# A change to a kernel

A Trainium2 kernel in raw Bass. Each change is traced through the code before it is run; then its result is given, and at the end why.

## The inputs

From the reference program:

~~~python
kernel_name = 'mk_xattn_ffn_d2_seqx_r4_6aefb0'
~~~

The reference program's inputs, by name, type and shape:

~~~text
x: float32 [8, 112, 256]
ctx_1024: float32 [8, 375, 256]
mask_SxS2_fk0: float32 [112, 375]
L0_xattn_w_q: float32 [256, 256]
L0_xattn_b_q: float32 [256]
L0_xattn_w_kv: float32 [256, 512]
L0_xattn_b_kv: float32 [512]
L0_xattn_w_out: float32 [256, 256]
L0_xattn_b_out: float32 [256]
L0_ffn_centroids: float32 [8, 256]
L0_ffn_Wp: float32 [256, 256]
L0_ffn_bp: float32 [256]
L0_ffn_W1: float32 [8, 256, 1024]
L0_ffn_b1: float32 [8, 1024]
L0_ffn_W2: float32 [8, 1024, 256]
L0_ffn_b2: float32 [8, 256]
L1_xattn_Wq: float32 [256, 256]
L1_xattn_Wkv: float32 [512, 256]
L1_xattn_Wout: float32 [256, 256]
L1_ffn_w1: float32 [1024, 256]
L1_ffn_conv_w: float32 [1024, 1, 3]
L1_ffn_conv_b: float32 [1024]
L1_ffn_w2: float32 [256, 1024]
~~~

## The kernel

This version passes the check below. Parts that the changes do not touch are left out, as marked.

~~~python
import concourse.bass as bass
from concourse import mybir
from contextlib import ExitStack
F32 = mybir.dt.float32
F32R = mybir.dt.float32r
BF16 = mybir.dt.bfloat16
I32 = mybir.dt.int32
U32 = mybir.dt.uint32
ALU = mybir.AluOpType
ACT = mybir.ActivationFunctionType
AX = mybir.AxisListType
B, S, D = 8, 112, 256
# ... lines 13 to 32 left out
def xattn_ffn_kernel(nc, x, ctx, mask, w_q0, b_q0, w_kv0, b_kv0, w_out0, b_out0, centroids, w_p, b_p,
# ... lines 34 to 39 left out
        return scope[-1].enter_context(nc.psum_tensor(name, list(shape), dt))
    phase_sems = []
    past_sems = []
    def sem(name):
        phase_sems.append(nc.alloc_semaphore(name))
        return phase_sems[-1]
    def begin_phase():
        if past_sems:
            nc.clear_and_free_semaphores(list(past_sems))
        past_sems.clear()
        past_sems.extend(phase_sems)
        phase_sems.clear()
    def end_phase():
        scope.pop()
    xn_rows = nc.dram_tensor("xn_rows", (T, D), F32)
    y_slots = nc.dram_tensor("y_slots", (NT * 128, D), F32)
    ct_dram = nc.dram_tensor("ct_dram", (B, 128, 2 * DC * SKP), F32)
    with main:
        x_sb = sb("x_sb", [S, B, D])
        ident = sb("ident", [128, 128])
        ones = sb("ones", [128, 128])
        xn = sb("xn", [S, B, D])
        w_ud = sb("w_ud", [128, 2 * D * FC])
        wu = w_ud[:, 0:FC * D].rearrange("p (c k) -> p c k", c=FC)
        wd = w_ud[:, FC * D:2 * FC * D].rearrange("p (c k) -> p c k", c=DC)
        wmean = sb("wmean", [128, 2])
        slot = sb("slot", [S, 2, B], U32)
        share = sb("share", [S, 2, B])
        wp_x = sb("wp_x", [128, DC, D + E])
        bp_x = sb("bp_x", [S, D + E])
        cen = sb("cen", [E, D])
        b1_nat = sb("b1_nat", [E * FC, 128])
        w_raw = sb("w_raw", [128, 4, DC, D])
        mask_sb = sb("mask_sb", [S, SK])
        w2_all = sb("w2_all", [128, E, FC * D])
        b1_t = sb("b1_t", [128, E, FC])
        cen_s = sb("cen_s", [E, 4])
        cen_c = sb("cen_c", [E, D])
        cen_t = sb("cen_t", [128, DC, E])
        cen_t2 = sb("cen_t2", [128, DC, E])
        cn = sb("rt_cn", [S, E])
        ncn1 = sb("rt_ncn1", [S, E])
        y_junk = sb("rt_y_junk", [S, D])
        nsq = sb("rt_nsq", [S, B])
        floor = sb("rt_floor", [S, B])
        root = sb("rt_root", [S, B])
        at = 0
        yx = w_ud[0:S, at:at + B * (D + E)].rearrange("p (b n) -> p b n", b=B)
        at += B * (D + E)
        y_xnt = w_ud[:, at:at + 4 * DC * S].rearrange("p (i c s) -> p i c s", i=4, c=DC)
        at += 4 * DC * S
        wp_t = w_ud[:, at:at + DC * D].rearrange("p (c d) -> p c d", c=DC)
        at += DC * D
        bp_t = w_ud[:, at:at + DC * S].rearrange("p (c s) -> p c s", c=DC)
        xn_kept = nc.alloc_semaphore("xn_kept")
        setup = ExitStack()
        scope.append(setup)
        with setup:
# ... lines 98 to 104 stand in the diff
                    nc.gpsimd.memset(ones[:], 1.0).then_inc(id_zero, 1)
# ... lines 106 to 111 stand in the diff
            n = [0]
            def bind(eng):
                def link(ins):
                    n[0] += 1
                    ins.then_inc(s, 1)
                    eng.wait_ge(s, n[0])
                return link
            return bind
        def load_w2(sp, e, done):
            sp.dma_start(w2_all[:, e].rearrange("p (c d) -> p c d", c=FC),
                         w_2[e].rearrange("(c p) d -> p c d", p=128)).then_inc(done, 16)
        def attention_layer(tag, scale, sources, transposed, x_from, bias_q, bias_kv, bias_out, mask):
            st = ExitStack()
            scope.append(st)
            with st:
                wr = sb(f"{tag}_wr", [128, 2, 4, DC, D], F32R)
                qz = sb(f"{tag}_qz", [128, 2, 2, DC, T], F32R)
                kp = sb(f"{tag}_kp", [128, 2, 2, DC, SKP], F32R)
                first = x_from is not None
                w2_flat = w2_all[:].rearrange("p e n -> p (e n)")
                lent_to = [2 * FC * D]
                def lent(rows, n):
                    lent_to[0] += n
                    return w2_flat[0:rows, lent_to[0] - n:lent_to[0]]
                if first:
                    ctx_sb = lent(KP, 3 * KC * D).rearrange("p (i c d) -> p i c d", i=3, c=KC)
                    ct_raw = sb(f"{tag}_ct_raw", [128, DC, SK])
                ct_bufs = 1 if first else 2
                ct_all = sb(f"{tag}_ct", [128, ct_bufs, 2, DC, SKP], F32R)
                vx = lent(KP, 2 * KC * H * 32).rearrange("p (i c h d) -> p i c h d", i=2, c=KC, h=H)
                es = lent(S, 2 * 4 * SKP).rearrange("p (i r n) -> p i r n", i=2, r=4)
                et = lent(KP, 2 * KC * 4 * S).rearrange("p (i c n) -> p i c n", i=2, c=KC)
                mx = sb(f"{tag}_mx", [S, 2, 4])
                shift = sb(f"{tag}_shift", [S, 2, 4])
                avs = lent(128, 2 * 4 * S).rearrange("p (i n) -> p i n", i=2)
                if first:
                    k_raw = sb(f"{tag}_k_raw", [128, DC, SKP])
                    ot_raw = sb(f"{tag}_ot_raw", [128, DC * S])
                else:
                    k_raw = lent(128, DC * SKP).rearrange("p (c n) -> p c n", c=DC)
                    ot_raw = lent(128, DC * S)
                rsum = sb(f"{tag}_rsum", [S, H])
                o_sb = sb(f"{tag}_o", [S, H, DH])
                ot = sb(f"{tag}_ot", [128, 2, DC * S], F32R)
                stats = sb(f"{tag}_stats", [S, B, 6])
                mv = sb(f"{tag}_mv", [S, B, 2])
                var = sb(f"{tag}_var", [S, B])
                power = sb(f"{tag}_power", [S, B])
                rstd = sb(f"{tag}_rstd", [S, B])
                tick = sb(f"{tag}_tick", [1, 4])
                side = sb(f"{tag}_side", [128, 2])
                if first:
                    xnt = sb(f"{tag}_xnt", [128, 2, DC, HALF], F32R)
                    qp = sb(f"{tag}_qp", [128, 2, DC, HALF], F32R)
                else:
                    xnt, qp = xh
                    back = w2_flat[0:S, 0:2 * B * D].rearrange("p (j b d) -> p j b d", j=2, b=B)
                if mask is None:
# ... lines 170 to 232 left out
                y_xt_out = sem(f"{tag}_y_xt_out")
                y_ps = sem(f"{tag}_y_ps")
                y_out = sem(f"{tag}_y_out")
                y_sq = sem(f"{tag}_y_sq")
                y_floor = sem(f"{tag}_y_floor")
                y_root = sem(f"{tag}_y_root")
                h_max = sem(f"{tag}_h_max")
                h_floor = sem(f"{tag}_h_floor")
                h_recip = sem(f"{tag}_h_recip")
                h_scale = sem(f"{tag}_h_scale")
                h_round = sem(f"{tag}_h_round")
                h_quant = sem(f"{tag}_h_quant")
                h_hi = sem(f"{tag}_h_hi")
                conv_in = sem(f"{tag}_conv_in")
                fw_out = sem(f"{tag}_fw_out")
                NQ = 4 * B
                keys0, values0 = [("k", 0, 0), ("k", 0, 1)], [("v", 0, 0), ("v", 0, 1)]
                queries0 = [("xt", 0, 0), ("xt", 0, 1), ("q", 0, 0), ("q", 0, 1)]
                if first:
                    order = [("ct", 0, 0), ("ct", 0, 1), ("bias",)] + queries0[:2] + keys0 + queries0[2:] + values0
                    order += [("bv",), ("bo",)]
                else:
                    order = [("wt", 1), ("wt", 0), ("wt", 2), ("wt", 3)] + [("fw", q) for q in range(3)] + keys0 + values0
                    order += [("fw", q) for q in range(3, 8)] + queries0
                    order += [("k", 1, 0), ("k", 1, 1), ("v", 1, 0), ("v", 1, 1)]
                late = 0 if first else 4
                ahead = 1 if first else 2
                parts = (0, 4, B) if first else (0, 3, 4, B)
                for t in range(-1, NQ + 4):
                    b, g = divmod(t, 4)
                    step = [("et", t, kc) for kc in range(KC)] + [("av", t - 1)]
                    step = [u for u in step if 0 <= u[1] < NQ]
                    work = [[("v", b + 1, 0)], [("avt", b - 1), ("k", b + 1, 0)], [("ot", b - 1), ("v", b + 1, 1), ("k", b + 1, 1)],
                            [("ct", b + 2, 0), ("ct", b + 2, 1), ("y", b - 1)]][g]
                    order += step + [u for u in work if 0 <= u[1] < B and (u[0] not in "kv" or u[1] >= ahead)]
                    order += {2: [("xt", 1, 0), ("xt", 1, 1)], 3: [("q", 1, 0)], 4: [("q", 1, 1)]}.get(t - late, [])
                    if first:
                        order += {14: [("wp",)], 15: [("cen",)], 18: [("fold",)]}.get(t, [])
                    else:
                        order += {24: [("h", 0)], 25: [("h", 1)]}.get(t, [])
                order = [u for u in order if first or u[0] != "ct"]
                place = {u: i for i, u in enumerate(order)}
                def bank(*unit):
                    return ring[place[unit] % 4]
                def wait_free(pe, *unit):
                    if place[unit] >= 4:
                        pe.wait_ge(ring_read[place[unit] % 4], place[unit] // 4)
                def wait_filled(eng, *unit):
                    eng.wait_ge(ring_filled[place[unit] % 4], place[unit] // 4 + 1)
                def wait_read(eng, *unit):
                    eng.wait_ge(ring_read[place[unit] % 4], place[unit] // 4 + 1)
                def is_filled(*unit):
                    return ring_filled[place[unit] % 4]
                def is_read(*unit):
                    return ring_read[place[unit] % 4]
                def columns(b):
                    return slice(b * S, (b + 1) * S)
                def head_sorted(t, e):
                    return t.rearrange("p (n e r d) -> p n e r d", e=2, r=4, d=DH)[:, :, e]
# ... lines 292 to 298 stand in the diff
                            sp.dma_start(ctx_sb[:, b % 3], ctx[b].rearrange("(c p) d -> p c d", p=KP))\
                                .then_inc(ctx_in[b % 3], 16)
                        def keep_context(b):
                            if b:
                                sp.wait_ge(ct_lo, 2 * b)
                            else:
                                wait_read(sp, "ct", 0, 0)
                                wait_read(sp, "ct", 0, 1)
                                sp.wait_ge(filled, 3)
                            sp.dma_start(ct_dram[b], ct_all[:, 0].rearrange("p i c n -> p (i c n)").bitcast(F32)).then_inc(ct_kept, 16)
                        def load_x(half):
                            bs = slice(4 * half, 4 * half + 4)
                            sp.dma_start(x_sb[:, bs], x_from.rearrange("b s d -> s b d")[:, bs]).then_inc(x_in[half], 16)
                        if first:
                            load_x(0)
                            load_ctx(0)
                            sp.dma_start(w_raw[:, 1], sources[1]).then_inc(w_in[1], 16)
                            sp.dma_start(b_row[:, 0:D], bias_q.rearrange("(o n) -> o n", o=1)).then_inc(b_in, 16)
                            sp.dma_start(b_row[:, D:3 * D], bias_kv.rearrange("(o n) -> o n", o=1)).then_inc(b_in, 16)
                            sp.dma_start(w_raw[:, 0], sources[0]).then_inc(w_in[0], 16)
                            for which in (2, 3):
                                sp.dma_start(w_raw[:, which], sources[which]).then_inc(w_in[which], 16)
                            load_x(1)
                            sp.dma_start(bo[:], bias_out.rearrange("(o n) -> o n", o=1)
                                         .broadcast_to([S, D])).then_inc(bo_in, 16)
                        if first:
                            load_ctx(1)
                            load_ctx(2)
                            sp.dma_start(wp_x[:, :, 0:D], w_p.rearrange("(c p) n -> p c n", p=128)).then_inc(small_in, 16)
                            sp.dma_start(bp_x[:, 0:D], b_p.rearrange("(o n) -> o n", o=1).broadcast_to([S, D]))\
                                .then_inc(small_in, 16)
                            sp.dma_start(cen[:], centroids).then_inc(small_in, 16)
                            sp.dma_start(b1_nat[:], b_1.rearrange("e (c p) -> (e c) p", p=128)).then_inc(small_in, 16)
                            for b in range(B):
                                if b == 2:
                                    for e in range(2):
                                        load_w2(sp, e, w2_first)
                                keep_context(b)
                                if b + 3 < B:
                                    load_ctx(b + 3)
                            for lo, hi in ((0, 4), (4, 7), (7, B)):
                                sp.wait_ge(y_normal, hi)
                                sp.dma_start(xn_rows.rearrange("(b s) d -> s b d", s=S)[:, lo:hi], xn[:, lo:hi]).then_inc(xn_kept, 16)
                            sp.wait_ge(w2_first, 32)
                            sp.wait_ge(ct_kept, 16 * B)
                            sp.wait_ge(small_in, 64)
                        else:
                            sp.dma_start(cw[:], conv_w.rearrange("(c p) o k -> p c (o k)", p=128)).then_inc(conv_in, 16)
                            sp.dma_start(cb[:], conv_b.rearrange("(c p) -> p c", p=128),
                                         allow_slow_non_contiguous=True).then_inc(conv_in, 16)
                            sp.wait_ge(conv_in, 32)
                    @block.gpsimd
                    def _(pool):
                        g_ = nc.gpsimd
                        def context(b, c):
                            wait_read(pool, "ct", b, c)
                            wait_filled(pool, "k", b - 1, 1)
                            wait_filled(pool, "v", b - 1, 1)
                            pool.wait_ge(ct_kept, 16 * b)
# ... lines 358 to 395 left out
                        def next_quantized(b):
# ... lines 397 to 399 left out
                            g_.tensor_scalar(xr[:, b], xr[:, b], NR, dq[:, 0, b:b + 1], ALU.subtract, ALU.mult).then_inc(h_quant, 1)
                        def norms(part, lo, hi):
# ... lines 402 to 404 left out
                            g_.tensor_tensor(root[:, lo:hi], floor[:, lo:hi], power[:, lo:hi], ALU.pow).then_inc(y_root, 1)
# ... lines 406 to 411 left out
                        def gather(b):
                            for j in range(2):
                                g_.indirect_dma_start(
                                    out=back[:, j, b], out_offset=None, in_=y_slots[:],
                                    in_offset=bass.IndirectOffsetOnAxis(ap=slot[:, j, b:b + 1], axis=0))\
                                    .then_inc(back_in[b], 16)
                        if not first:
                            load_turned(0)
                            for b in range(4):
                                gather(b)
                            load_turned(1)
                        g_.memset(power[:], -0.5).then_inc(filled, 1)
                        if first:
                            g_.memset(ct_all[:, 0, :, :, SK:SKP].bitcast(F32), 0.0).then_inc(filled, 1)
                            g_.memset(vx[:, :, :, :, DH:32], 1.0).then_inc(filled, 1)
                        pool.wait_ge(filled, 1)
                        deviation(0)
                        if not first:
                            deviation(1)
                            for b in range(4, B):
                                gather(b)
                        for t in range(-1, NQ + 4):
                            b, g = divmod(t, 4)
                            if t == late:
                                deviation(len(parts) - 2)
                            if g == 0 and 0 <= b and b + 2 < B and not first:
                                load_turned(b + 2)
                            if g == 1:
                                if ahead <= b + 1 < B:
                                    keys(b + 1, 0)
                                if b >= 1 and mask is None:
                                    biased(b - 1)
                            if g == 2:
                                if b >= 1:
                                    output(b - 1)
                                if ahead <= b + 1 < B:
                                    keys(b + 1, 1)
                            if g == 3 and b + 2 < B and first:
                                context(b + 2, 0)
                                context(b + 2, 1)
                            if g == 0 and b >= 2:
                                next_deviation(b - 2)
                                if not first:
                                    next_normal(b - 2)
                            if g == 2 and b >= 2 and not first:
                                next_quantized(b - 2)
                            if first and t == 13:
                                pool.wait_ge(cen_ss, 1)
                                g_.tensor_scalar(cen_s[:, 1:2], cen_s[:, 0:1], 1e-14, None, ALU.max).then_inc(cen_pow, 1)
                                pool.wait_ge(cen_pow, 1)
                                g_.tensor_tensor(cen_s[:, 3:4], cen_s[:, 1:2], power[0:E, 0:1], ALU.pow).then_inc(cen_pow, 1)
                                pool.wait_ge(cen_pow, 2)
                                g_.tensor_scalar(cen_s[:, 2:3], cen_s[:, 3:4], 0.95, 1.0, ALU.mult, ALU.min).then_inc(cen_pow, 1)
                            if first and t == 17:
                                pool.wait_ge(cen_turned, 1)
                                g_.tensor_tensor(cen_t2[:], cen_t[:], cen_t[:], ALU.mult).then_inc(cen_sq, 1)
                        if first:
                            next_deviation(B - 1)
# ... lines 470 to 475 stand in the diff
                        def weight(n, which):
                            if transposed:
                                wait_filled(act, "wt", which)
                                src = bank("wt", which)[:, 0:DC * D]
                            else:
                                act.wait_ge(w_in[which], 16)
                                src = w_raw[:, which].rearrange("p c d -> p (c d)")
                            dst = wr[:, 0, which].rearrange("p c d -> p (c d)")
                            if which < 2:
                                for e in range(2):
                                    a.activation(by_row_group(dst, e), head_sorted(src, e), ACT.Copy).then_inc(w_hi, 1)
                            else:
                                a.activation(dst, src, ACT.Copy).then_inc(w_hi, 2)
                        def context(b, c):
                            wait_filled(act, "ct", b, c)
                            if b == 0:
                                a.activation(ct_all[:, 0, 0, c, 0:SK], bank("ct", b, c)[:, 0:SK], ACT.Copy).then_inc(ct_first, 1)
                                return
                            if b >= 2:
                                act.wait_ge(ct_lo, 2 * (b - 2) + c + 1)
                            a.activation(ct_raw[:, c], bank("ct", b, c)[:, 0:SK], ACT.Copy).then_inc(is_read("ct", b, c), 1)
                        def keys(b, m):
                            wait_filled(act, "k", b, m)
                            src = bank("k", b, m)[:, 0:SKP]
                            if b > ahead:
                                act.wait_ge(k_lo, 2 * (b - 1 - ahead) + m + 1)
                            dst, done = (k_raw[:, m], is_read("k", b, m)) if b >= ahead else (kp[:, b, 0, m], k_first)
                            if mask is None:
                                a.activation(dst, src, ACT.Identity, bias=b_col[:, DC + m:DC + m + 1]).then_inc(done, 1)
                            else:
                                a.activation(dst, src, ACT.Copy).then_inc(done, 1)
                        def values(b, n):
                            wait_filled(act, "v", b, n)
                            if b >= 2:
                                wait_filled(act, "av", 4 * (b - 2) + 3)
                            chunks = (2, 1)[n]
                            dst = vx[:, b % 2, 2 * n:2 * n + chunks, :, 0:DH].rearrange("p c h d -> p (c h) d")
                            src = bank("v", b, n)[0:KP, 0:chunks * D].rearrange("p (h d) -> p h d", d=DH)
                            a.activation(dst, src, ACT.Copy).then_inc(is_read("v", b, n), 1)
                        def normal(half, c):
                            wait_filled(act, "xt", half, c)
                            if half:
                                wait_filled(act, "q", 0, 1)
                            a.activation(xnt[:, 0, c], bank("xt", half, c)[:, 0:HALF], ACT.Copy).then_inc(xt_hi, 1)
                        def queries(half, m):
                            wait_filled(act, "q", half, m)
                            src = bank("q", half, m)[:, 0:HALF]
                            if half:
                                act.wait_ge(qz_even, 2 * m + 2)
                                act.wait_ge(qz_odd, 2 * m + 2)
                            if mask is None:
                                a.activation(qp[:, 0, m], src, ACT.Identity, bias=b_col[:, m:m + 1]).then_inc(q_hi, 1)
                            else:
                                a.activation(qp[:, 0, m], src, ACT.Copy).then_inc(q_hi, 1)
                        def odd_heads(half, m):
                            act.wait_ge(side_out, 1)
                            cols = slice(half * HALF, (half + 1) * HALF)
                            act.wait_ge(q_hi, DC * half + m + 1)
# ... lines 534 to 696 left out
                    @block.vector
# ... lines 698 to 939 left out
                    @block.tensor
                    def _(pe):
# ... lines 942 to 1095 left out
                        def turned_h(c):
                            pe.wait_ge(h_quant, B // 2)
# ... lines 1098 to 1259 left out
        def experts_phase(next_weights):
            st = ExitStack()
            scope.append(st)
            with st:
# ... lines 1264 to 1283 left out
                end_tile = sb("rt_end_tile", [S, E])
                first_tile = sb("rt_first_tile", [S, E])
                at_slot = sb("rt_at_slot", [S, B, E])
                at_pair = sb("rt_at_pair", [S, 2, B, E])
                slot_f = sb("rt_slot_f", [S, 2, B])
                tile_f = sb("rt_tile_f", [S, 2 * B])
                place_f = sb("rt_place_f", [S, 2 * B])
                token_in = sb("rt_token_in", [S, 2 * B, 2, NT + 1], BF16)
                source = sb("rt_source", [128, NT], U32)
                tile_of_i = sb("rt_tile_of_i", [S, 2 * B, NT + 1], I32)
                row_of_i = sb("rt_row_of_i", [S, 2 * B, NT + 1], I32)
                past = sb("rt_past", [1, NT, E])
                expert_f = sb("rt_expert_f", [1, NT])
                expert = sb("rt_expert", [1, NT], I32)
                w1_s = sb("w1_s", [128, 3, DC, F])
                xg = sb("ex_xg", [128, 3, D])
                xg_t = sb("ex_xg_t", [128, 2, D])
                h_t = sb("ex_h_t", [128, 2, FC, 128])
                y_sb = sb("ex_y_sb", [128, 2, D])
                wsum = sb("wsum", [128, 2])
                wrec = sb("wrec", [128, 2])
                scratch = sb("ex_scratch", [S, 2, B, D])
                at_place = scratch[:, 0, 0:4].rearrange("p b d -> p (b d)").bitcast(BF16).rearrange("p (n i) -> p n i", i=128)
                n_of = 2 * B * (NT + 1)
                tail = scratch[:, 1, 4:B].rearrange("p b d -> p (b d)")
                tile_of = tail[:, 0:n_of].rearrange("p (n i) -> p n i", n=2 * B)
                in_tile = scratch[:, 0, 4:6].rearrange("p b d -> p (b d)")[:, 0:n_of].rearrange("p (n i) -> p n i", n=2 * B)
                row_of = tail[:, n_of:2 * n_of].rearrange("p (n i) -> p n i", n=2 * B)
                hb = [pb(f"ex_h{i}", (128, 1024)) for i in range(2)]
                yb = [pb(f"ex_y{i}") for i in range(2)]
                tb = [pb(f"ex_t{i}") for i in range(2)]
                w2_in = sem("ex_w2_in")
                b2_in = sem("ex_b2_in")
                flat_out = sem("ex_flat_out")
                counted = sem("ex_counted")
                consts_out = sem("ex_consts_out")
                pair_ready = sem("rt_pair_ready")
                root2_ready = sem("rt_root2_ready")
                chosen_out = sem("rt_chosen_out")
                rank_ps = sem("rt_rank_ps")
                place_out = sem("rt_place_out")
                source_ps = sem("rt_source_ps")
                source_out = sem("rt_source_out")
                slot_out = sem("rt_slot_out")
                expert_out = sem("rt_expert_out")
                w1_in = [sem(f"ex_w1_in{i}") for i in range(3)]
                xg_in = [sem(f"ex_xg_in{i}") for i in range(3)]
                xg_ps = sem("ex_xg_ps")
                xg_out = sem("ex_xg_out")
                b1_out = sem("ex_b1_out")
                h_ps = sem("ex_h_ps")
                h_out = sem("ex_h_out")
                e_ps = sem("ex_e_ps")
                e_out = sem("ex_e_out")
                e_stored = [sem(f"ex_e_stored{i}") for i in range(2)]
                ffn_in = sem("ex_ffn_in")
                next_in = sem("ex_next_in")
                ws_out = sem("ex_ws_out")
                ws_ps = sem("ex_ws_ps")
# ... lines 1343 to 1349 stand in the diff
                            load_w2(sp, e, w2_in)
                        sp.dma_start(b2_all[:], b_2.rearrange("(o e) d -> o e d", o=1)
                                     .broadcast_to([128, E, D])).then_inc(b2_in, 16)
                        def load_w1(i):
                            at = sp.value_load(expert[0:1, i:i + 1], min_val=0, max_val=E - 1)
                            sp.dma_start(w1_s[:, i % 3], w_1[bass.ds(at, 1)].rearrange("o (c p) f -> p (o c) f", p=128))\
                                .then_inc(w1_in[i % 3], 16)
                        sp.wait_ge(expert_out, 1)
                        for i in range(NT):
                            if i == 1:
                                sp.dma_start(wu, w_up.rearrange("(c p) k -> p c k", p=128)).then_inc(ffn_in, 16)
                                sp.dma_start(wd, w_down.rearrange("(c p) k -> p c k", p=128)).then_inc(ffn_in, 16)
                            if i == 8:
                                for which in range(4):
                                    sp.dma_start(w_raw[:, which], next_weights[which]).then_inc(next_in, 16)
                                sp.dma_start(mask_sb[:], mask).then_inc(next_in, 16)
                            if i + 3 < NT:
                                sp.wait_ge(h_ps, 2 * i + 2)
                                load_w1(i + 3)
                            sp.wait_ge(e_out, i + 1)
                            sp.dma_start(y_slots[i * 128:(i + 1) * 128], y_sb[:, i % 2]).then_inc(e_stored[i % 2], 16)
                        sp.wait_ge(next_in, 80)
                        sp.wait_ge(e_stored[0], 16 * ((NT + 1) // 2))
                        sp.wait_ge(e_stored[1], 16 * (NT // 2))
                    @block.gpsimd
                    def _(pool):
                        g = nc.gpsimd
                        g.memset(power[:], 0.5).then_inc(flat_out, 1)
                        g.iota(whole["expert_no"][:], pattern=[[0, B], [1, E]], base=0, channel_multiplier=0).then_inc(counted, 1)
                        pool.wait_ge(counted, 1)
                        g.tensor_copy(real["expert_no"][:], whole["expert_no"][:]).then_inc(consts_out, 1)
                        g.memset(earlier[:], 1.0).then_inc(flat_out, 1)
                        g.memset(lower[:], 1.0).then_inc(flat_out, 1)
                        g.memset(ones_b[:], 1.0).then_inc(flat_out, 1)
                        g.memset(chosen[:, B], 0.0).then_inc(flat_out, 1)
                        g.iota(whole["tile_no"][:], pattern=[[1, NT], [0, E]], base=0, channel_multiplier=0).then_inc(counted, 1)
                        g.iota(whole["place_no"][:], pattern=[[1, 128]], base=0, channel_multiplier=0).then_inc(counted, 1)
                        g.iota(whole["row_no"][:], pattern=[[0, 1]], base=0, channel_multiplier=1).then_inc(counted, 1)
                        for j in range(2):
                            g.iota(row_of_i[:, j * B:(j + 1) * B], pattern=[[S, B], [0, NT + 1]], base=0, channel_multiplier=0)\
                                .then_inc(counted, 1)
                        g.iota(tile_of_i[:], pattern=[[0, 2 * B], [1, NT + 1]], base=0, channel_multiplier=0)\
                            .then_inc(counted, 1)
                        pool.wait_ge(flat_out, 5)
                        g.affine_select(out=earlier[:], in_=earlier[:], compare_op=ALU.is_gt, fill=0.0, base=0,
                                        pattern=[[1, S]], channel_multiplier=-1).then_inc(consts_out, 1)
                        g.affine_select(out=lower[:], in_=lower[:], compare_op=ALU.is_ge, fill=0.0, base=0,
                                        pattern=[[1, E], [-1, E]], channel_multiplier=0).then_inc(consts_out, 1)
                        pool.wait_ge(counted, 7)
                        g.tensor_copy(tile_of, tile_of_i[:]).then_inc(consts_out, 1)
                        g.tensor_copy(row_of, row_of_i[:]).then_inc(consts_out, 1)
                        for n in ("tile_no", "place_no", "row_no"):
                            g.tensor_copy(real[n][:], whole[n][:]).then_inc(consts_out, 1)
                        pool.wait_ge(xn_kept, 48)
                        pool.wait_ge(source_out, 1)
                        for i in range(NT):
                            if i >= 3:
                                pool.wait_ge(xg_ps, i - 2)
                            g.indirect_dma_start(out=xg[:, i % 3], out_offset=None, in_=xn_rows[:],
# ... lines 1409 to 1414 left out
                    @block.scalar
# ... lines 1416 to 1434 left out
                    @block.vector
# ... lines 1436 to 1563 left out
                    @block.tensor
# ... lines 1565 to 1619 left out
                        for i in range(NT):
                            if i + 2 < NT:
                                turn(i + 2)
                            if i + 1 < NT:
                                up(i + 1)
                            down(i)
            end_phase()
        def bit_ffn_phase():
            st = ExitStack()
            scope.append(st)
            with st:
                HB = B // 2
                stats = sb("bf_stats", [S, 6])
                mv = sb("bf_mv", [S, 2])
                var = sb("bf_var", [S, 1])
                rstd = sb("bf_rstd", [S, 1])
                power = sb("bf_power", [S, 1])
                conv = sb("bf_conv", [128, 2, HB, S])
                hs = sb("bf_hs", [128, FC, T])
                hr = sb("bf_hr", [128, 4, HALF], I32)
                hq = sb("bf_hq", [128, FC, T], BF16)
                peak = sb("bf_peak", [S, B, FC])
                diag = sb("bf_diag", [S, B, S])
                tick = sb("bf_tick", [1, 1])
                pt = pb("bf_t", (128, 1024))
                pu = [pb(f"bf_u{i}") for i in range(3)]
                pa = [pb(f"bf_a{i}") for i in range(2)]
                pr = [pb("bf_r"), pa[1]]
                pd = [[pt[:, at:at + D] for at in (0, 512, D, 512 + D)], [pu[0], pu[1], pu[2], pa[0]]]
                stats_out = sem("bf_stats_out")
                var_out = sem("bf_var_out")
                mv_out = sem("bf_mv_out")
                power_out = sem("bf_power_out")
                rstd_out = sem("bf_rstd_out")
                xn_out = sem("bf_xn_out")
                xq_out = sem("bf_xq_out")
                xr_out = sem("bf_xr_out")
                xh_out = sem("bf_xh_out")
                t_ps = sem("bf_t_ps")
                t_hi = sem("bf_t_hi")
                t_lo = sem("bf_t_lo")
                u_ps = sem("bf_u_ps")
                c_mid = sem("bf_c_mid")
                c_left = sem("bf_c_left")
                c_right = sem("bf_c_right")
                s_out = sem("bf_s_out")
                m_out = sem("bf_m_out")
                a_ps = sem("bf_a_ps")
                a_out = sem("bf_a_out")
                dg = sem("bf_dg")
                r_ps = sem("bf_r_ps")
                hr_out = sem("bf_hr_out")
                hq_out = sem("bf_hq_out")
                d_ps = sem("bf_d_ps")
                d_out = sem("bf_d_out")
                stored = sem("bf_stored")
                link_dve = chain("bf_dve_chain")
                def batches(half):
                    return range(HB * half, HB * half + HB)
# ... lines 1679 to 1685 stand in the diff
                            sp.wait_ge(d_out, hi)
                            sp.dma_start(out.rearrange("b s d -> s b d")[:, lo:hi], x_sb[:, lo:hi]).then_inc(stored, 16)
                        sp.wait_ge(stored, 48)
                    @block.gpsimd
                    def _(pool):
                        g = nc.gpsimd
                        g.memset(power[:], -0.5).then_inc(power_out, 1)
                        pool.wait_ge(power_out, 1)
                        pool.wait_ge(mv_out, 1)
                        g.tensor_scalar(var[:], mv[:, 1:2], LN_EPS, None, ALU.add).then_inc(var_out, 1)
                        pool.wait_ge(var_out, 1)
                        g.tensor_tensor(rstd[:], var[:], power[:], ALU.pow).then_inc(rstd_out, 1)
                        pool.wait_ge(rstd_out, 1)
                        g.tensor_scalar(xn[:, B - 1], x_sb[:, B - 1], mv[:, 0:1], rstd[:, 0:1], ALU.subtract, ALU.mult)\
                            .then_inc(xn_out, 1)
                        pool.wait_ge(xq_out, 1)
# ... lines 1702 to 1707 stand in the diff
                        a.activation(tick[:], ones[0:1, 0:1], ACT.Silu)
                        def upper():
                            act.wait_ge(t_ps, 1)
                            a.activation(xh[1][:, 0], pt[:].rearrange("p (c n) -> p c n", c=2)[:, :, 0:HALF], ACT.Copy).then_inc(t_hi, 1)
                        def middle(half, j):
                            n = FC * half + j
                            act.wait_ge(u_ps, n + 1)
                            if n >= 2:
                                act.wait_ge(s_out, n - 1)
                            a.activation(conv[:, n % 2].rearrange("p b s -> p (b s)"), pu[n % 3][:, 0:HALF], ACT.Identity,
                                         bias=cb[:, j:j + 1], scale=cw[:, j, 1:2]).then_inc(c_mid, 1)
                        def silu(half, j):
                            n = FC * half + j
                            act.wait_ge(c_right, n + 1)
                            a.activation(hs[:, j, columns(half)], conv[:, n % 2].rearrange("p b s -> p (b s)"),
                                         ACT.Silu).then_inc(s_out, 1)
                        def rounded(half, j):
                            n = FC * half + j
                            act.wait_ge(hr_out, n + 1)
                            a.activation(hq[:, j, columns(half)], hr[:, n % 4], ACT.Copy).then_inc(hq_out, 1)
                        def diagonal(half):
                            act.wait_ge(a_out, half + 1)
                            for b in batches(half):
                                last = a.activation(diag[:, b], ident[0:S, 0:S], ACT.Identity, scale=rs[:, 1, b:b + 1])
                            last.then_inc(dg, 1)
                        for half in range(2):
                            middle(half, 0)
                            for j in range(FC):
                                if j + 1 < FC:
                                    middle(half, j + 1)
                                silu(half, j)
                                if half == 0 and j == 3:
                                    upper()
                                if half and j == 3:
                                    diagonal(0)
                                if half and j >= 6:
                                    rounded(0, j - 6)
                        rounded(0, 2)
                        diagonal(1)
                        for j in range(3, FC):
                            rounded(0, j)
                        for j in range(FC):
                            rounded(1, j)
                    @block.vector
                    def _(dve):
                        link = link_dve(dve)
                        v = nc.vector
                        def moments():
                            link(v.bn_stats(stats[:], x_sb[:, B - 1]))
                            v.bn_aggr(mv[:], stats[:]).then_inc(mv_out, 1)
                        def scales(which, bs, wide_am, am_of):
                            link(v.tensor_reduce(am[:, which, bs], wide_am, AX.X, ALU.max, apply_absolute_value=True))
                            link(v.tensor_scalar(am[:, which, bs], am[:, which, bs], 1e-5, None, ALU.max))
                            link(v.reciprocal(rs[:, which, bs], am[:, which, bs]))
                            link(v.tensor_scalar(dq[:, which, bs], am[:, which, bs], wmean[0:S, am_of:am_of + 1], 1.0 / 127.0,
                                                 ALU.mult, ALU.mult))
                            return v.tensor_scalar(rs[:, which, bs], rs[:, which, bs], 127.0, None, ALU.mult)
                        def last_scales():
                            dve.wait_ge(xn_out, 1)
# ... lines 1767 to 1827 left out
                    @block.tensor
                    def _(pe):
                        def turned():
                            pe.wait_ge(xh_out, 1)
# ... lines 1832 to 1938 left out
~~~

## The check

Each version is built for the chip and then run in the instruction-level simulator with its race detector on. The run must end, and the outputs must be finite and agree with the reference within bounds. A version can fail by a data race, a semaphore race, a deadlock, NaN or inf, wrong values, a read of memory that it has not written, or a refusal by the build. The simulator fills memory that was never written with NaN and refuses most reads of bytes that still belong to an earlier tile.

## Change 1, to the kernel above

~~~diff
--- before.py
+++ after.py
@@ -98,7 +98,7 @@
             id_zero = sem("id_zero")
             id_done = sem("id_done")
             begin_phase()
-            with nc.Block() as block:
+            with nc.Block(no_gpsimd_drain=True) as block:
                 @block.gpsimd
                 def _(pool):
                     nc.gpsimd.memset(ident[:], 0.0).then_inc(id_zero, 1)
@@ -106,6 +106,8 @@
                     pool.wait_ge(id_zero, 1)
                     nc.gpsimd.affine_select(out=ident[:], in_=ident[:], compare_op=ALU.not_equal, fill=1.0,
                                             base=0, pattern=[[-1, 128]], channel_multiplier=1).then_inc(id_done, 1)
+                    pool.wait_ge(id_done, 1)
+                    pool.wait_ge(id_zero, 2)
         end_phase()
         def chain(name):
             s = sem(name)
@@ -292,7 +294,7 @@
                 def by_row_group(t, e):
                     return t.rearrange("p (n r e d) -> p n r e d", r=4, e=2, d=DH)[:, :, :, e]
                 begin_phase()
-                with nc.Block() as block:
+                with nc.Block(no_gpsimd_drain=True) as block:
                     @block.sync
                     def _(sp):
                         def load_ctx(b):
@@ -470,6 +472,9 @@
                             norms(0, 0, 4)
                             norms(1, 4, B - 1)
                             norms(2, B - 1, B)
+                            pool.wait_ge(y_root, 3)
+                        else:
+                            pool.wait_ge(h_quant, B - 1)
                     @block.scalar
                     def _(act):
                         a = nc.scalar
@@ -1343,7 +1348,7 @@
                 wq_out = sem("ex_wq_out")
                 link_dve = chain("ex_dve_chain")
                 begin_phase()
-                with nc.Block() as block:
+                with nc.Block(no_gpsimd_drain=True) as block:
                     @block.sync
                     def _(sp):
                         for e in range(2, E):
@@ -1679,7 +1684,7 @@
                 def columns(half):
                     return slice(half * HALF, (half + 1) * HALF)
                 begin_phase()
-                with nc.Block() as block:
+                with nc.Block(no_gpsimd_drain=True) as block:
                     @block.sync
                     def _(sp):
                         for lo, hi in ((0, HB), (HB, HB + 2), (HB + 2, B)):
@@ -1702,6 +1707,7 @@
                         g.tensor_scalar(xr[:, B - 1], xn[:, B - 1], rs[:, 0, B - 1:B], NR, ALU.mult, ALU.add).then_inc(xr_out, 1)
                         pool.wait_ge(xr_out, 1)
                         g.tensor_scalar(xr[:, B - 1], xr[:, B - 1], NR, dq[:, 0, B - 1:B], ALU.subtract, ALU.mult).then_inc(xh_out, 1)
+                        pool.wait_ge(xh_out, 1)
                     @block.scalar
                     def _(act):
                         a = nc.scalar
~~~

### Trace

1. The hunks in order.
   - Setup block: `nc.Block()` becomes `nc.Block(no_gpsimd_drain=True)`. It holds Pool work on `ident` and `ones`, with semaphores `id_zero` and `id_done`.
   - Setup block tail: two Pool waits, `id_done` at 1 and `id_zero` at 2.
   - Attention block: same flag. It serves two layers (`first` true and false).
   - Attention Pool tail: `y_root` at 3 for the first layer, `h_quant` at B - 1 = 7 for the other.
   - Experts block: same flag, no wait added.
   - Bit FFN block: same flag, and a Pool wait on `xh_out` at 1.
   - No buffer, bank, shape or index changes.

2. What the drain protected. `begin_phase` clears `past_sems`, then moves the current phase's semaphores there. So a phase's semaphores are cleared when the next phase begins, straight after its block. Buffers of the scope are reused at that point too. Without the drain, an engine instruction of Pool may still run when its sequencer reaches the block end; the PSUM page says that a sequencer-only instruction waits for dispatch, not completion. It is therefore enough that in each block every Pool increment and write is covered by some wait inside the block.

3. Setup block. Pool issues `memset(ident)` (`id_zero` 1), `memset(ones)` (`id_zero` 2), `wait_ge(id_zero, 1)`, then `affine_select` with `id_done` 1. The total of `id_zero` is 2 and of `id_done` is 1, so both new waits can be met, and they name exact final counts. Is `ones` covered? `id_done` alone would say nothing by name of that memset, but `wait_ge(id_zero, 2)` needs both memsets. All three instructions are complete before Pool leaves, and the clear in the next `begin_phase` follows. `wait_ge(id_zero, 1)` is untouched.

4. Attention, first layer: is `y_root` at 3 reachable? `norms(0, 0, 4)`, `norms(1, 4, B - 1)`, `norms(2, B - 1, B)` each end in `g_.tensor_tensor(root...).then_inc(y_root, 1)`. That is three calls and a count of 3. The wait sits after all of them on the same queue, so it cannot precede its own producers. No loop forms, because Pool waits only on its own issued work.

5. Does that wait cover the other Pool increments of this layer? `filled` reaches 3: Pool waits for 1, and SP waits for 3 in `keep_context(0)`. `cen_pow` goes to 1 and 2 with Pool waits; the third increment, at t = 13, is `cen_s[:, 2:3]`, whose consumer is in left-out lines. `cen_sq` at t = 17 precedes the `("fold",)` unit of t = 18, whose wait is likewise left out. The `ct`, `keys` and `output` increments feed operands that PE consumes, and the `biased` one an operand of VectorE, mostly unprinted. All these instructions precede the last `root` op on Pool's queue. The PSUM page calls the GpSimd queue strict FIFO and the GPSIMD page says a completed instruction is one done on all eight cores; but it also says a core may start N+1 before other cores finish N. When the last instruction is complete on all eight cores, each core has passed through its share of all the earlier ones in order. So the final completion carries the earlier core work with it, even without a consumer's wait.

6. Attention, second layer: the count of `h_quant`. The loop is `for t in range(-1, NQ + 4)` with NQ = 32, so t ends at 35. `next_quantized(b - 2)` runs when g == 2, b >= 2 and not first.
   - First call: t = 10, b = 2, so batch 0.
   - Middle: t = 22, b = 5, so batch 3.
   - Last: t = 34, b = 8, so batch 6.
   
   That is seven calls, each with one `then_inc(h_quant, 1)`, so the count is 7 = B - 1. The wait is met exactly. A constant of 8 would have hung; batch 7 is quantized in the bit FFN block through `xh_out`.

7. Is anything issued on Pool after the t = 34 op? At t = 35, g = 3: the branch needs `first`, and `t == late` is false, so nothing. `next_deviation(6)` and `next_normal(6)` run at t = 32, and `output(7)` fires at t = 34 in the same `g == 2` pass but before `next_quantized` in source order. So the waited instruction is the last in the queue, as in the first layer.

8. Pool-issued DMAs are a separate question, since FIFO completion of compute says nothing of their landing. In the second layer `gather(b)` increments `back_in[b]` by 16, twice a batch; the data in `back` is needed to form the residual, and the waits on it are in left-out lines. `load_turned` likewise reads the kept context for the matmuls of each batch. The first layer's DMAs shown are SP's, and SP ends with waits on `w2_first`, `ct_kept` and `small_in`. Every Pool transfer here has a consumer whose result is computed in the same block, so their completion should be waited on by those consumers.

9. Experts block, the only one without a new wait. Pool's compute: `flat_out` gets power, `earlier`, `lower`, `ones_b`, `chosen`, which is 5, and Pool waits 5. `counted` gets 1 + 3 + 2 + 1 = 7, and Pool waits 7. `consts_out` gets 1 + 2 + 2 + 3 = 8 and Pool does not wait for it in the printed lines. Is the last `tensor_copy` of `row_no` possibly still running at block end? Pool later waits `source_out` at 1; `source` holds gathered row numbers built from `row_of`, `tile_of` and the place and row constants by other engines. Those operands must be complete before `source` exists. The exact `consts_out` wait lies in left-out lines, but the dataflow demands it. After that Pool issues only the printed gathers into `xg`, plus what stands in lines 1409 to 1414.

10. The gathers themselves: `if i >= 3: pool.wait_ge(xg_ps, i - 2)`; the `xg_in` completions are needed by PE's `turn(i)` for each tile. The chain then runs up, down, `e_out`, SP's store of tile i, and SP ends on `e_stored[0]` and `e_stored[1]` at their full counts. The last tile's store cannot complete unless its gather has landed. So the block end, through SP, lies behind the last Pool DMA. The missing wait is covered by this chain.

11. Bit FFN block. Pool: `power_out`, `var_out`, `rstd_out` and `xr_out` are each waited by Pool; `xn_out` is waited in `last_scales`. The last op raises `xh_out` to 1, and PE's `turned` waits for 1. The new wait is met by the one increment.

12. Names and placement. `y_root` and `h_quant` are made unconditionally in `attention_layer` and stand in scope. The new `else` pairs with the final `if first:`, outside the t loop. Whether the builder accepts `no_gpsimd_drain` is not something the Trainium skill says; the name reads as an existing option of the block.

13. Weighing. No wait has an unreachable count: 2, 1, 3, 7 and 1 all match. The riskiest place is the experts block, where a `consts_out` increment or a gather could be uncovered at the block end; `wait_ge(source_out, 1)` and SP's `e_stored` waits close it. The residual risk is a left-out Pool increment nobody waits on. The forecast is a pass.

Verdict before the run: it passes the check (chance of passing: 83 in 100).

### Result

The version passed the check. It also gave the right result on a Trainium2 chip.

## Why change 1 passed

A near version failed with a data race:

~~~text
RaceCondition: Single-core race (core 0)
READ(ident) without proper synchronization with prior op WRITE(ident) which is Pool instruction #8, but this READ is only synchronized with Pool instructions through #5.
Prior Instruction I-55 :  PL TensorScalarAffineSelect out=[dt.float32@ident_set:[[128, 128], [1, 128]]] in=[R[Pool_val_1065353216_56], dt.float32@ident_set:[[128, 128], [1, 128]]] base=0 pattern=[[-1, 128]] channel_multiplier=1 compare_op=AluOpType.not_equal fill_value=nan  update:S[id_done]++1
[cut]
~~~

From that version to this one:

~~~diff
--- before.py
+++ after.py
@@ -107,4 +107,6 @@
                     nc.gpsimd.affine_select(out=ident[:], in_=ident[:], compare_op=ALU.not_equal, fill=1.0,
                                             base=0, pattern=[[-1, 128]], channel_multiplier=1).then_inc(id_done, 1)
+                    pool.wait_ge(id_done, 1)
+                    pool.wait_ge(id_zero, 2)
         end_phase()
         def chain(name):
@@ -471,4 +473,7 @@
                             norms(1, 4, B - 1)
                             norms(2, B - 1, B)
+                            pool.wait_ge(y_root, 3)
+                        else:
+                            pool.wait_ge(h_quant, B - 1)
                     @block.scalar
                     def _(act):
@@ -1703,4 +1708,5 @@
                         pool.wait_ge(xr_out, 1)
                         g.tensor_scalar(xr[:, B - 1], xr[:, B - 1], NR, dq[:, 0, B - 1:B], ALU.subtract, ALU.mult).then_inc(xh_out, 1)
+                        pool.wait_ge(xh_out, 1)
                     @block.scalar
                     def _(act):
~~~

The weakest place is the setup block. Its last Pool instruction is the `affine_select` that rewrites `ident`, and no other engine in that block waits for `id_done`. Later blocks read `ident`. With `no_gpsimd_drain=True` the block end no longer waits for Pool's queue, and a skill page (PSUM) says a sequencer-only instruction waits only for the dispatch of earlier engine instructions, not for their completion.

The near version ran without `pool.wait_ge(id_done, 1)`. Its message names the pair's write, `TensorScalarAffineSelect` I-55, Pool instruction #8, updating `S[id_done]`, while the read of `ident` was synchronized only through Pool #5. The reading instruction is cut from the message. The added waits on `id_done` at 1 and `id_zero` at 2 put both memsets and the select before Pool leaves the block. In the kernel before the change, plain `nc.Block()` kept the Pool drain, which likely gave that order.

The rule, from the message and that page: without the drain, Pool's last writes need a completion wait before a later block uses them. The other added waits can be met: `y_root` reaches 3 by three `norms` calls, `h_quant` reaches 7 at t = 10, 14, 18, 22, 26, 30, 34, and `xh_out` reaches 1. What each of those alone prevents was not run. The experts block passes without a new wait.

The trace in hindsight. The forecast was right. Step 3 decided it, by matching both setup waits to their final counts, though it spoke of the semaphore clear and `ones` and did not follow `ident` to its later readers, the pair the near version's message shows. Steps 5, 8 and 9 rested partly on left-out lines: the waits on `cen_sq`, `back_in` and `consts_out`, and the last increment of `cen_pow`. Step 12 guessed that the builder takes `no_gpsimd_drain`; the run settles that. It also settles, for the checker, the doubt of step 13 about a Pool increment that nobody waits on.

To carry over. When the Pool drain at a block's end is switched off, find the last Pool compute write of each block, and every Pool-issued DMA there, and check that a completion wait inside that block covers each, above all where no other engine there consumes it and a later block reads the buffer.
